# DLRM top half: embedding lookup, pairwise dot products, three-layer MLP

A Trainium2 kernel in raw Bass, and a series of changes to it. Each change is traced through the code, then its result is given.

A batch of 512 samples is handled as four tiles of 128, each sample having 27 feature vectors of width 128. Most tables are read by indirect DMA into `emb`, transposed on the tensor engine into one of two `feat_ps` banks and copied into `embT`. The features in `ONEHOT` reach `embT` through matmuls of a one-hot matrix with three bf16 parts of the table. Per tile, `gram` forms dot products from `embT`, the scalar and vector engines copy them into `z_sb`, `merge` selects the valid half, and three matmul layers produce the output. The scalar, vector and tensor bodies all walk the single list `STEPS`, and counting semaphores such as `feat_done`, `feat_out` and `gram_out` order the buffers between them.

## The inputs

The reference program's inputs, by name, type and shape:

~~~text
r_bottom_output: float32 [512, 128]
ids: int32 [512, 26]
tbl_0: float32 [125000, 128]
tbl_1: float32 [1000, 128]
tbl_2: float32 [1000, 128]
tbl_3: float32 [1000, 128]
tbl_4: float32 [1250, 128]
tbl_5: float32 [1000, 128]
tbl_6: float32 [12500, 128]
tbl_7: float32 [1000, 128]
tbl_8: float32 [12500, 128]
tbl_9: float32 [1250, 128]
tbl_10: float32 [1250, 128]
tbl_11: float32 [1250, 128]
tbl_12: float32 [12500, 128]
tbl_13: float32 [12500, 128]
tbl_14: float32 [12500, 128]
tbl_15: float32 [12500, 128]
tbl_16: float32 [1000, 128]
tbl_17: float32 [1250, 128]
tbl_18: float32 [1000, 128]
tbl_19: float32 [1000, 128]
tbl_20: float32 [1000, 128]
tbl_21: float32 [12500, 128]
tbl_22: float32 [1000, 128]
tbl_23: float32 [12500, 128]
tbl_24: float32 [1250, 128]
tbl_25: float32 [1250, 128]
W_top1: float32 [479, 512]
b_top1: float32 [512]
W_top2: float32 [512, 256]
b_top2: float32 [256]
W_top3: float32 [256, 1]
~~~

## The kernel

This version passes the check below.

~~~python
import concourse.bass as bass
from concourse import mybir
from contextlib import ExitStack
P = 128
B = 512
T = B // P
D = 128
NF = 27
FP = 32
NJ = 4
Q = P // NJ
HALF = NF // 2 + 1
NBLK = 4
TOP = NF - 1 - HALF
H1, H2 = 512, 256
C1, C2 = H1 // P, H2 // P
ONEHOT = [1, 2, 3, 5, 7, 16]
GATHER = [f for f in range(26) if f not in ONEHOT]
NO = len(ONEHOT)
NG = len(GATHER)
SLOTS = [0] + [f + 1 for f in GATHER] + [f + 1 for f in ONEHOT]
OR = 8
OP = 125
TB = 4
_CUTS = [*range(0, NG - 1, TB), NG, NG + 1] if NG % TB == 0 else [*range(0, NG, TB), NG, NG + 1]
BATCHES = list(zip(_CUTS[:-1], _CUTS[1:]))
NBT = len(BATCHES)
NBANK = 2
NTBL = 4
GH = 8
NH = Q // GH
def steps():
    hot = [("hot", i) for i in range(NO)]
    turn = [[("turn", t, n) for n in range(NBT)] for t in range(T)]
    out = hot[:2]
    for n, x in enumerate(hot[2:]):
        out += turn[0][n:n + 1] + [x]
    out += turn[0][NO - 2:]
    for t in range(T - 1):
        gram = [("gram", t, h) for h in range(NH)]
        l1, l2, l3 = ([(layer, t)] for layer in ("l1", "l2", "l3"))
        nxt = turn[t + 1]
        if t == 0:
            out += gram[:1] + nxt[:1] + gram[1:3] + nxt[1:2] + gram[3:] + nxt[2:3] + l1 + nxt[3:4] + l2 + nxt[4:] + l3
        else:
            out += gram[:3] + nxt[:1] + gram[3:] + nxt[1:2] + l1 + nxt[2:3] + l2 + nxt[3:4] + l3 + nxt[4:]
    t = T - 1
    return out + [("gram", t, h) for h in range(NH)] + [("l1", t), ("l2", t), ("l3", t)]
STEPS = steps()
FEATURES = [x for x in STEPS if x[0] in ("hot", "turn")]
TAKERS = ["act" if x[0] == "hot" or x[1] == 0 or x[2] % 2 == 0 else "dve" for x in FEATURES]
def column(s, row):
    c = s if s < row < s + HALF else s + HALF
    return c if row < NF and c < NF and c != row and s < HALF else None
def pair_place():
    places = []
    for a in range(FP // 8):
        for b in range(NBLK):
            for row in range(FP):
                c = column(NBLK * b + a, row)
                if c is not None:
                    i, j = sorted((SLOTS[row], SLOTS[c]))
                    places.append((FP * a + row, b, i * NF - i * (i + 1) // 2 + j - i - 1))
    return places
def tower(nc, bottom, ids, ids_t, tbls, w1p, w1b, b1, w2, b2, w3, out):
    fp32, bf16, fp16, i32 = (mybir.dt.float32, mybir.dt.bfloat16, mybir.dt.float16, mybir.dt.int32)
    ALU = mybir.AluOpType
    ACT = mybir.ActivationFunctionType
    ctx = ExitStack()
    with ctx:
        def sb(name, shape, dt=fp32):
            return ctx.enter_context(nc.sbuf_tensor(name, shape, dt))
        def ps(name, shape):
            return ctx.enter_context(nc.psum_tensor(name, shape, fp32))
        def sem(name):
            return ctx.enter_context(nc.semaphore(name))
        ident = sb("ident", [P, P])
        ids_sb = sb("ids_sb", [P, T, 26], i32)
        emb = sb("emb", [P, T, NG + 1, D])
        embT = sb("embT", [P, T, Q, NJ, FP])
        z_sb = sb("z_sb", [P, 2, 2, NBLK, NJ, Q])
        place_i = sb("place_i", [P, NBLK, NJ, GH], i32)
        place_f = sb("place_f", [P, NBLK, NJ, GH])
        other = sb("other", [P, NBLK, NJ, GH], i32)
        w1p_sb = sb("w1p_sb", [P, NBLK, H1])
        w1b_sb = sb("w1b_sb", [P, H1])
        w2_sb = sb("w2_sb", [P, C1, H2])
        w3_sb = sb("w3_sb", [P, C2])
        b1_sb = sb("b1_sb", [P, C1])
        b2_sb = sb("b2_sb", [P, C2])
        h1_sb = sb("h1_sb", [P, C1, P])
        h2_sb = sb("h2_sb", [P, C2, P])
        y_sb = sb("y_sb", [1, B])
        row_i = sb("row_i", [P, OR], i32)
        row_f = sb("row_f", [P, OR])
        tbl_sb = sb("tbl_sb", [P, NTBL, OR, D])
        rest_sb = sb("rest_sb", [P, 2, OR, D])
        low_sb = sb("low_sb", [P, 2, OR, D], bf16)
        ids_bc = sb("ids_bc", [P, NTBL, B], i32)
        ids_h = sb("ids_h", [P, 2, B], fp16)
        hot = sb("hot", [P, 2, OR, B], bf16)
        feat_ps = [ps(f"feat_ps{i}", [P, TB * P]) for i in range(NBANK)]
        gram_ps = [ps(f"gram_ps{i}", [P, GH, P]) for i in range(2)]
        low_ps = ps("low_ps", [P, 4, P])
        high_ps = ps("high_ps", [P, 4, P])
        h1_ps = [low_ps[:, 0, :], low_ps[:, 1, :], high_ps[:, 0, :], high_ps[:, 1, :]]
        h2_ps = [low_ps[:, 2, :], high_ps[:, 2, :]]
        y_ps = high_ps[0:1, 3, :]
        ids_in = sem("ids_in")
        bottom_in = sem("bottom_in")
        w1_in, w2_in, w3_in, bias_in = sem("w1_in"), sem("w2_in"), sem("w3_in"), sem("bias_in")
        tbl_in = [sem(f"tbl_in{i}") for i in range(NTBL)]
        idbc_in = [sem(f"idbc_in{i}") for i in range(NTBL)]
        gathered = [[sem(f"gathered{t}_{n}") for n in range(NBT)] for t in range(T)]
        const_set = sem("const_set")
        ident_zero = sem("ident_zero")
        place_set = sem("place_set")
        row_ready = sem("row_ready")
        pad_zero = sem("pad_zero")
        idh_ready = sem("idh_ready")
        rest_ready = sem("rest_ready")
        low_ready = sem("low_ready")
        hot_ready = sem("hot_ready")
        z_zero = sem("z_zero")
        place_ready = sem("place_ready")
        other_ready = sem("other_ready")
        z_ready = sem("z_ready")
        feat_done = sem("feat_done")
        feat_out = {"act": sem("feat_out_act"), "dve": sem("feat_out_dve")}
        gram_done = sem("gram_done")
        gram_out = {"act": sem("gram_out_act"), "dve": sem("gram_out_dve")}
        l1_done, l2_done, l3_done = sem("l1_done"), sem("l2_done"), sem("l3_done")
        h1_act, h1_dve, h2_act, h2_dve = sem("h1_act"), sem("h1_dve"), sem("h2_act"), sem("h2_dve")
        y_out = sem("y_out")
        stored = sem("stored")
        block = ctx.enter_context(nc.Block())
        def wait_hot(eng, i):
            eng.wait_ge(feat_done, FEATURES.index(("hot", i)) + 1)
        def wait_taken(eng, u):
            e = TAKERS[u]
            eng.wait_ge(feat_out[e], sum(TAKERS[v] == e for v in range(u + 1)))
        def wait_features(eng, t):
            last = max(FEATURES.index(("turn", t, NBT - 1)), FEATURES.index(("hot", NO - 1)))
            for e in ("act", "dve"):
                eng.wait_ge(feat_out[e], sum(TAKERS[v] == e for v in range(last + 1)))
        def take_feature(eng, copy, x):
            u = FEATURES.index(x)
            eng.wait_ge(feat_done, u + 1)
            bank = feat_ps[u % NBANK]
            if x[0] == "hot":
                src = bank[:].rearrange("p (j q t) -> p t j q", t=T, j=NJ)
                dst = embT[:, :, :, :, NG + 1 + x[1]].rearrange("p t q j -> p t j q")
            else:
                s0, s1 = BATCHES[x[2]]
                src = bank[:, 0:(s1 - s0) * P].rearrange("p (s j q) -> p j q s", s=s1 - s0, j=NJ)
                dst = embT[:, x[1], :, :, s0:s1].rearrange("p q j s -> p j q s")
            copy(dst, src).then_inc(feat_out[TAKERS[u]], 1)
        def take_gram(eng, copy, t, h, quadrants, who):
            n = t * NH + h
            eng.wait_ge(gram_done, n + 1)
            if n == 0:
                eng.wait_ge(z_zero, 1)
            if h == 0 and t >= 2:
                eng.wait_ge(l1_done, 2 * (t - 1))
            for j in quadrants:
                own = gram_ps[n % 2][FP * j:FP * (j + 1), :, FP * j:FP * (j + 1)]\
                    .rearrange("p q (w b a) -> p w b q a", w=2, a=4)
                for a in range(4):
                    nb = sum(NBLK * b + a < HALF for b in range(NBLK))
                    last = copy(z_sb[FP * a:FP * (a + 1), t % 2, :, 0:nb, j, h * GH:(h + 1) * GH],
                                own[:, :, 0:nb, :, a])
            last.then_inc(gram_out[who], 1)
        def merge(dve, t, h):
            n = t * NH + h
            for e in ("act", "dve"):
                dve.wait_ge(gram_out[e], n + 1)
            if n == 0:
                dve.wait_ge(other_ready, 1)
            part = z_sb[:, t % 2, :, :, :, h * GH:(h + 1) * GH]
            nc.vector.copy_predicated(part[:, 0], other[:], part[:, 1]).then_inc(z_ready, 1)
        def relu(eng, who, out, src, bias):
            if who == "act":
                return nc.scalar.activation(out, src, ACT.Relu, bias=bias)
            return nc.vector.tensor_scalar(out, src, bias, 0.0, ALU.add, ALU.max)
        def layer1_out(eng, who, t):
            first, done = (0, h1_act) if who == "act" else (2, h1_dve)
            if t == 0:
                eng.wait_ge(bias_in, 32)
            eng.wait_ge(l1_done, 2 * t + 1 + (who == "dve"))
            for c in (first, first + 1):
                last = relu(eng, who, h1_sb[:, c, :], h1_ps[c], b1_sb[:, c:c + 1])
            last.then_inc(done, 1)
        def layer2_out(eng, who, t):
            m, done = (0, h2_act) if who == "act" else (1, h2_dve)
            eng.wait_ge(l2_done, 2 * t + 1 + m)
            relu(eng, who, h2_sb[:, m, :], h2_ps[m], b2_sb[:, m:m + 1]).then_inc(done, 1)
        @block.sync
        def _(sp):
            def load_table(i):
                if i >= NTBL:
                    wait_hot(sp, i - NTBL)
                sp.dma_start(ids_bc[:, i % NTBL, :], ids_t[ONEHOT[i]:ONEHOT[i] + 1, :].to_broadcast([P, B]))\
                  .then_inc(idbc_in[i % NTBL], 16)
                sp.dma_start(tbl_sb[0:OP, i % NTBL, :, :],
                             tbls[ONEHOT[i]].rearrange("(p r) d -> p r d", r=OR)).then_inc(tbl_in[i % NTBL], 16)
            sp.dma_start(ids_sb[:], ids.rearrange("(p t) f -> p t f", p=P)).then_inc(ids_in, 16)
            load_table(0)
            load_table(1)
            sp.dma_start(emb[:, :, 0, :], bottom.rearrange("(p t) d -> p t d", p=P)).then_inc(bottom_in, 16)
            load_table(2)
            load_table(3)
            sp.dma_start(w1p_sb[:], w1p).then_inc(w1_in, 16)
            sp.dma_start(w1b_sb[:], w1b).then_inc(w1_in, 16)
            sp.dma_start(w2_sb[:], w2.rearrange("(k p) n -> p k n", p=P)).then_inc(w2_in, 16)
            with nc.allow_non_contiguous_dma(reason="a few hundred bias and W_top3 values"):
                sp.dma_start(b1_sb[:], b1.rearrange("(c p) -> p c", p=P)).then_inc(bias_in, 16)
                sp.dma_start(b2_sb[:], b2.rearrange("(c p) -> p c", p=P)).then_inc(bias_in, 16)
                sp.dma_start(w3_sb[:], w3.rearrange("(c p) o -> p (c o)", p=P)).then_inc(w3_in, 16)
            for i in range(NTBL, NO):
                load_table(i)
            sp.wait_ge(y_out, T)
            sp.dma_start(out.rearrange("b o -> o b"), y_sb[:]).then_inc(stored, 16)
            sp.wait_ge(stored, 16)
        @block.gpsimd
        def _(pool):
            pool.memset(ident[:], 0.0).then_inc(ident_zero, 1)
            pool.iota(row_i[:], pattern=[[1, OR]], base=0, channel_multiplier=OR).then_inc(const_set, 1)
            pool.iota(place_i[:], pattern=[[-NBLK, NBLK], [0, NJ], [0, GH]], base=0,
                      channel_multiplier=1).then_inc(place_set, 1)
            pool.wait_ge(ident_zero, 1)
            pool.affine_select(out=ident[:], in_=ident[:], compare_op=ALU.not_equal, fill=1.0, base=0,
                               pattern=[[-1, P]], channel_multiplier=1).then_inc(const_set, 1)
            pool.wait_ge(ids_in, 16)
            for t in range(T):
                for n, (s0, s1) in enumerate(BATCHES):
                    for s in range(max(s0, 1), s1):
                        f = GATHER[s - 1]
                        pool.indirect_dma_start(emb[:, t, s, :], None, tbls[f],
                                                bass.IndirectOffsetOnAxis(ids_sb[:, t, f:f + 1], 0))\
                            .then_inc(gathered[t][n], 16)
        @block.scalar
        def _(act):
            def cast_ids(i):
                act.wait_ge(idbc_in[i % NTBL], 16 * (i // NTBL + 1))
                if i >= 2:
                    act.wait_ge(hot_ready, OR * (i - 1))
                nc.scalar.copy(ids_h[0:OP, i % 2, :], ids_bc[0:OP, i % NTBL, :]).then_inc(idh_ready, 1)
            cast_ids(0)
            for x in STEPS:
                if x[0] == "hot" and x[1] + 1 < NO:
                    cast_ids(x[1] + 1)
                if x in FEATURES and TAKERS[FEATURES.index(x)] == "act":
                    take_feature(act, nc.scalar.copy, x)
                elif x[0] == "gram":
                    take_gram(act, nc.scalar.copy, x[1], x[2], (2, 3), "act")
                elif x[0] == "l1":
                    layer1_out(act, "act", x[1])
                elif x[0] == "l2":
                    layer2_out(act, "act", x[1])
                elif x[0] == "l3":
                    t = x[1]
                    act.wait_ge(l3_done, t + 1)
                    nc.scalar.copy(y_sb[:].rearrange("o (p t) -> o p t", t=T)[:, :, t], y_ps).then_inc(y_out, 1)
        @block.vector
        def _(dve):
            nc.vector.memset(z_sb[:].rearrange("p u w b j q -> p (u w b j q)"), 0.0).then_inc(z_zero, 1)
            dve.wait_ge(const_set, 2)
            nc.vector.tensor_copy(row_f[:], row_i[:]).then_inc(row_ready, 1)
            dve.wait_ge(row_ready, 1)
            for i in range(NO):
                b, a = i % 2, i % NTBL
                upper = tbl_sb[0:OP, a].bitcast(bf16).rearrange("p r (d w) -> p r d w", w=2)[:, :, :, 1]
                middle = rest_sb[0:OP, b].bitcast(bf16).rearrange("p r (d w) -> p r d w", w=2)[:, :, :, 1]
                dve.wait_ge(idh_ready, i + 1)
                if i >= 2:
                    wait_hot(dve, i - 2)
                for r in range(OR):
                    nc.vector.tensor_scalar(hot[0:OP, b, r, :], ids_h[0:OP, b, :], row_f[0:OP, r:r + 1],
                                            None, ALU.is_equal).then_inc(hot_ready, 1)
                dve.wait_ge(tbl_in[a], 16 * (i // NTBL + 1))
                nc.vector.tensor_tensor(rest_sb[0:OP, b], tbl_sb[0:OP, a], upper, ALU.subtract)\
                    .then_inc(rest_ready, 1)
                dve.wait_ge(rest_ready, i + 1)
                nc.vector.tensor_tensor(low_sb[0:OP, b], rest_sb[0:OP, b], middle, ALU.subtract)\
                    .then_inc(low_ready, 1)
                if i == 1:
                    nc.vector.memset(embT[:, :, :, :, NF:FP].rearrange("p t q j s -> p (t q j) s"), 0.0)\
                        .then_inc(pad_zero, 1)
                if i == 2:
                    dve.wait_ge(place_set, 1)
                    for a in range(4):
                        nc.vector.tensor_scalar(place_f[FP * a:FP * (a + 1)], place_i[FP * a:FP * (a + 1)],
                                                float(-FP * a - a - HALF // 2), None, ALU.add)\
                            .then_inc(place_ready, 1)
                    dve.wait_ge(place_ready, 4)
                    nc.vector.tensor_tensor(place_f[:], place_f[:], place_f[:], ALU.mult).then_inc(place_ready, 1)
                    dve.wait_ge(place_ready, 5)
                    nc.vector.tensor_scalar(other[:], place_f[:], float((HALF // 2 - 1) ** 2) + 0.5, None,
                                            ALU.is_gt).then_inc(other_ready, 1)
            for x in STEPS:
                if x in FEATURES and TAKERS[FEATURES.index(x)] == "dve":
                    take_feature(dve, nc.vector.tensor_copy, x)
                elif x[0] == "gram":
                    t = x[1]
                    take_gram(dve, nc.vector.tensor_copy, t, x[2], (0, 1), "dve")
                    merge(dve, t, x[2])
                elif x[0] == "l1":
                    layer1_out(dve, "dve", x[1])
                elif x[0] == "l2":
                    layer2_out(dve, "dve", x[1])
        @block.tensor
        def _(pe):
            def hot_table(i):
                b, a, u = i % 2, i % NTBL, FEATURES.index(("hot", i))
                upper = tbl_sb[0:OP, a].bitcast(bf16).rearrange("p r (d w) -> p r d w", w=2)[:, :, :, 1]
                middle = rest_sb[0:OP, b].bitcast(bf16).rearrange("p r (d w) -> p r d w", w=2)[:, :, :, 1]
                pe.wait_ge(tbl_in[a], 16 * (i // NTBL + 1))
                if u >= NBANK:
                    wait_taken(pe, u - NBANK)
                for r in range(OR):
                    pe.wait_ge(hot_ready, OR * i + r + 1)
                    nc.tensor.matmul(feat_ps[u % NBANK][:], upper[:, r, :], hot[0:OP, b, r, :],
                                     start=(r == 0), stop=False)
                pe.wait_ge(rest_ready, i + 1)
                for r in range(OR):
                    nc.tensor.matmul(feat_ps[u % NBANK][:], middle[:, r, :], hot[0:OP, b, r, :],
                                     start=False, stop=False)
                pe.wait_ge(low_ready, i + 1)
                for r in range(OR):
                    last = nc.tensor.matmul(feat_ps[u % NBANK][:], low_sb[0:OP, b, r, :], hot[0:OP, b, r, :],
                                            start=False, stop=(r == OR - 1))
                last.then_inc(feat_done, 1)
            def transposes(t, n):
                s0, s1 = BATCHES[n]
                u = FEATURES.index(("turn", t, n))
                if n == 0 and t == 0:
                    pe.wait_ge(bottom_in, 16)
                    pe.wait_ge(const_set, 2)
                pe.wait_ge(gathered[t][n], 16 * (s1 - max(s0, 1)))
                wait_taken(pe, u - NBANK)
                for s in range(s0, s1):
                    last = nc.tensor.transpose(feat_ps[u % NBANK][:, (s - s0) * P:(s - s0 + 1) * P],
                                               emb[:, t, s, :], ident[:])
                last.then_inc(feat_done, 1)
            def gram(t, h):
                if h == 0:
                    wait_features(pe, t)
                    if t == 0:
                        pe.wait_ge(pad_zero, 1)
                n = t * NH + h
                if n >= 2:
                    for who in ("act", "dve"):
                        pe.wait_ge(gram_out[who], n - 1)
                for g in range(GH):
                    q = h * GH + g
                    own = embT[:, t, q, :, :]
                    moving = bass.AP(own.tensor, own.offset, [own.ap[0], [FP, NJ], [HALF, 2], [1, 16]])
                    last = nc.tensor.matmul(
                        gram_ps[n % 2][:, g, :].rearrange("p (j w s) -> p j w s", j=NJ, w=2),
                        own.rearrange("p j s -> p (j s)"), moving, start=True, stop=True)
                last.then_inc(gram_done, 1)
            def layer1(t):
                if t == 0:
                    pe.wait_ge(w1_in, 32)
                else:
                    pe.wait_ge(y_out, t)
                for c in range(C1):
                    nc.tensor.matmul(h1_ps[c].rearrange("p (j q) -> p j q", j=NJ),
                                     w1b_sb[:, c * P:(c + 1) * P],
                                     embT[:, t, :, :, 0].rearrange("p q j -> p j q"),
                                     start=(c % 2 == 0), stop=False, skip_group_check=True)
                pe.wait_ge(z_ready, NH * (t + 1))
                for c in range(C1):
                    for b in range(NBLK):
                        rows = P if NBLK * b + 3 < HALF else FP * (HALF - NBLK * b)
                        last = nc.tensor.matmul(h1_ps[c], w1p_sb[0:rows, b, c * P:(c + 1) * P],
                                                z_sb[0:rows, t % 2, 0, b, :, :].rearrange("p j q -> p (j q)"),
                                                start=False, stop=(b == NBLK - 1), skip_group_check=True)
                    if c % 2:
                        last.then_inc(l1_done, 1)
            def layer2(t):
                if t == 0:
                    pe.wait_ge(w2_in, 16)
                pe.wait_ge(h1_act, t + 1)
                for m in range(C2):
                    for c in range(C1):
                        if m == 0 and c == 2:
                            pe.wait_ge(h1_dve, t + 1)
                        last = nc.tensor.matmul(h2_ps[m], w2_sb[:, c, m * P:(m + 1) * P], h1_sb[:, c, :],
                                                start=(c == 0), stop=(c == C1 - 1))
                    last.then_inc(l2_done, 1)
            def layer3(t):
                if t == 0:
                    pe.wait_ge(w3_in, 16)
                pe.wait_ge(h2_act, t + 1)
                pe.wait_ge(h2_dve, t + 1)
                for m in range(C2):
                    last = nc.tensor.matmul(y_ps, w3_sb[:, m:m + 1], h2_sb[:, m, :],
                                            start=(m == 0), stop=(m == C2 - 1))
                last.then_inc(l3_done, 1)
            for x in STEPS:
                if x[0] == "hot":
                    hot_table(x[1])
                elif x[0] == "turn":
                    transposes(x[1], x[2])
                elif x[0] == "gram":
                    gram(x[1], x[2])
                elif x[0] == "l1":
                    layer1(x[1])
                elif x[0] == "l2":
                    layer2(x[1])
                else:
                    layer3(x[1])
_TABLES = [f"tbl_{f}" for f in range(26)]
def kernel(**inputs):
    import numpy as _np
    import concourse.bacc as _bacc
    from concourse import mybir as _mybir
    from concourse.bass_utils import run_bass_kernel_spmd as _run
    nc = _bacc.Bacc("TRN2", target_bir_lowering=False, num_devices=1)
    pairs = NF * (NF - 1) // 2
    w1 = _np.asarray(inputs["W_top1"])
    ids = _np.asarray(inputs["ids"])
    w1_pairs = _np.zeros((P, NBLK, H1), w1.dtype)
    for part, block, row in pair_place():
        w1_pairs[part, block] = w1[row]
    laid = {
        "r_bottom_output": inputs["r_bottom_output"],
        "ids": ids,
        "ids_t": ids.T,
        **{name: inputs[name] for name in _TABLES},
        "w1_pairs": w1_pairs,
        "w1_bottom": w1[pairs:],
        "b_top1": inputs["b_top1"], "W_top2": inputs["W_top2"], "b_top2": inputs["b_top2"],
        "W_top3": inputs["W_top3"],
    }
    arrays, aps = {}, {}
    for name, a in laid.items():
        a = _np.ascontiguousarray(a)
        arrays[f"in_{name}_dram"] = a
        aps[name] = nc.dram_tensor(f"in_{name}_dram", a.shape, _mybir.dt.from_np(a.dtype),
                                   kind="ExternalInput").ap()
    out = nc.dram_tensor("out_0_dram", (B, 1), _mybir.dt.float32, kind="ExternalOutput").ap()
    tower(nc, aps["r_bottom_output"], aps["ids"], aps["ids_t"], [aps[n] for n in _TABLES],
          aps["w1_pairs"], aps["w1_bottom"], aps["b_top1"], aps["W_top2"], aps["b_top2"],
          aps["W_top3"], out)
    r = _run(nc, [arrays], core_ids=[0])
    return r.results[0]["out_0_dram"]
~~~

## The check

Each version is built for the chip and then run in the instruction-level simulator with its race detector on. The run must end, and the outputs must be finite and agree with the reference within bounds. A version can fail by a data race (a PSUM bank conflict among them), a semaphore race, a deadlock, NaN or inf, wrong values, a read of memory that it has not written, or a refusal by the build. The simulator fills memory that was never written with NaN and refuses most reads of bytes that still belong to an earlier tile.

## Change 1, to the kernel above

~~~diff
--- before.py
+++ after.py
@@ -14,7 +14,7 @@
 TOP = NF - 1 - HALF
 H1, H2 = 512, 256
 C1, C2 = H1 // P, H2 // P
-ONEHOT = [1, 2, 3, 5, 7, 16]
+ONEHOT = [1, 2, 3, 5, 7]
 GATHER = [f for f in range(26) if f not in ONEHOT]
 NO = len(ONEHOT)
 NG = len(GATHER)
@@ -22,7 +22,7 @@
 OR = 8
 OP = 125
 TB = 4
-_CUTS = [*range(0, NG - 1, TB), NG, NG + 1] if NG % TB == 0 else [*range(0, NG, TB), NG, NG + 1]
+_CUTS = [*range(0, NG - 1, TB), NG, NG + 1]
 BATCHES = list(zip(_CUTS[:-1], _CUTS[1:]))
 NBT = len(BATCHES)
 NBANK = 2
@@ -32,20 +32,20 @@
 def steps():
     hot = [("hot", i) for i in range(NO)]
     turn = [[("turn", t, n) for n in range(NBT)] for t in range(T)]
-    out = hot[:2]
-    for n, x in enumerate(hot[2:]):
-        out += turn[0][n:n + 1] + [x]
-    out += turn[0][NO - 2:]
-    for t in range(T - 1):
-        gram = [("gram", t, h) for h in range(NH)]
-        l1, l2, l3 = ([(layer, t)] for layer in ("l1", "l2", "l3"))
-        nxt = turn[t + 1]
-        if t == 0:
-            out += gram[:1] + nxt[:1] + gram[1:3] + nxt[1:2] + gram[3:] + nxt[2:3] + l1 + nxt[3:4] + l2 + nxt[4:] + l3
-        else:
-            out += gram[:3] + nxt[:1] + gram[3:] + nxt[1:2] + l1 + nxt[2:3] + l2 + nxt[3:4] + l3 + nxt[4:]
-    t = T - 1
-    return out + [("gram", t, h) for h in range(NH)] + [("l1", t), ("l2", t), ("l3", t)]
+    gram = [[("gram", t, h) for h in range(NH)] for t in range(T)]
+    out = list(hot)
+    for n, x in enumerate(turn[0]):
+        out.insert(out.index(hot[min(NO - 1, NO - 3 + n // 2)]) + (n >= 4), x) if n < 6 else out.append(x)
+    left = list(turn[1])
+    for x in gram[0]:
+        out += [x, left.pop(0)]
+    out += left
+    for x, y in zip(gram[1], [("l1", 0), ("l2", 0), ("l3", 0), None]):
+        out += [x, y] if y else [x]
+    out += turn[2][:3] + [("l1", 1)] + turn[2][3:4] + [("l2", 1)] + turn[2][4:]
+    out += gram[2][:1] + [("l3", 1)] + gram[2][1:]
+    out += turn[3][:3] + [("l1", 2)] + turn[3][3:4] + [("l2", 2)] + turn[3][4:5] + [("l3", 2)] + turn[3][5:]
+    return out + gram[3] + [("l1", 3), ("l2", 3), ("l3", 3)]
 STEPS = steps()
 FEATURES = [x for x in STEPS if x[0] in ("hot", "turn")]
 TAKERS = ["act" if x[0] == "hot" or x[1] == 0 or x[2] % 2 == 0 else "dve" for x in FEATURES]
@@ -148,7 +148,7 @@
             eng.wait_ge(feat_done, u + 1)
             bank = feat_ps[u % NBANK]
             if x[0] == "hot":
-                src = bank[:].rearrange("p (j q t) -> p t j q", t=T, j=NJ)
+                src = bank[:].rearrange("p (t j q) -> p t j q", t=T, j=NJ)
                 dst = embT[:, :, :, :, NG + 1 + x[1]].rearrange("p t q j -> p t j q")
             else:
                 s0, s1 = BATCHES[x[2]]
@@ -177,7 +177,9 @@
             if n == 0:
                 dve.wait_ge(other_ready, 1)
             part = z_sb[:, t % 2, :, :, :, h * GH:(h + 1) * GH]
-            nc.vector.copy_predicated(part[:, 0], other[:], part[:, 1]).then_inc(z_ready, 1)
+            for b in range(NBLK):
+                last = nc.vector.copy_predicated(part[:, 0, b], other[:, b], part[:, 1, b])
+            last.then_inc(z_ready, 1)
         def relu(eng, who, out, src, bias):
             if who == "act":
                 return nc.scalar.activation(out, src, ACT.Relu, bias=bias)
@@ -203,10 +205,9 @@
                   .then_inc(idbc_in[i % NTBL], 16)
                 sp.dma_start(tbl_sb[0:OP, i % NTBL, :, :],
                              tbls[ONEHOT[i]].rearrange("(p r) d -> p r d", r=OR)).then_inc(tbl_in[i % NTBL], 16)
-            sp.dma_start(ids_sb[:], ids.rearrange("(p t) f -> p t f", p=P)).then_inc(ids_in, 16)
             load_table(0)
             load_table(1)
-            sp.dma_start(emb[:, :, 0, :], bottom.rearrange("(p t) d -> p t d", p=P)).then_inc(bottom_in, 16)
+            sp.dma_start(emb[:, :, 0, :], bottom.rearrange("(t p) d -> p t d", p=P)).then_inc(bottom_in, 16)
             load_table(2)
             load_table(3)
             sp.dma_start(w1p_sb[:], w1p).then_inc(w1_in, 16)
@@ -240,6 +241,7 @@
                             .then_inc(gathered[t][n], 16)
         @block.scalar
         def _(act):
+            act.dma_start(ids_sb[:], ids.rearrange("(t p) f -> p t f", p=P)).then_inc(ids_in, 16)
             def cast_ids(i):
                 act.wait_ge(idbc_in[i % NTBL], 16 * (i // NTBL + 1))
                 if i >= 2:
@@ -260,7 +262,7 @@
                 elif x[0] == "l3":
                     t = x[1]
                     act.wait_ge(l3_done, t + 1)
-                    nc.scalar.copy(y_sb[:].rearrange("o (p t) -> o p t", t=T)[:, :, t], y_ps).then_inc(y_out, 1)
+                    nc.scalar.copy(y_sb[0:1, t * P:(t + 1) * P], y_ps).then_inc(y_out, 1)
         @block.vector
         def _(dve):
             nc.vector.memset(z_sb[:].rearrange("p u w b j q -> p (u w b j q)"), 0.0).then_inc(z_zero, 1)
~~~

The change drops feature 16 from `ONEHOT`, recuts the gather batches, rewrites the order in `steps()`, reorders samples as t-major, splits the `copy_predicated` in `merge`, and moves the `ids_sb` load to the scalar queue. Two things are to be checked: whether every batch in `BATCHES` fits the `TB * P` columns of a `feat_ps` bank, and whether `wait_features` at t = 0 covers every copy into `embT` that `gram` reads.

With five one-hot features `NG` is 21, so `_CUTS = [*range(0, NG - 1, TB), NG, NG + 1]` gives 0, 4, 8, 12, 16, 21, 22. The fifth of the six batches is (16, 21): five slots of 128 columns. Each `feat_ps` tensor is `[P, TB * P]`, 512 columns, which the PSUM page of the Trainium skill gives as one whole bank of fp32. The step ("turn", 0, 4) belongs to "act" because `x[1] == 0`. While the scalar body is built, `take_feature` forms `bank[:, 0:(s1 - s0) * P]` with an end of 640 on a dimension of 512, so the operand lies outside the tensor.

`out.insert` puts batch 4 right after hot 4, then batch 5 at that same position, so batch 5 has index 9 and batch 4 index 10. `wait_features` takes the `max` of 9 and 8 (hot 4) and waits for 10 increments, while the copy of slots 16 to 20 is the eleventh. That second fault shows only when the kernel runs, and the slice stops the build before that.

Verdict: the build refuses it.

Result: the version was refused by the build.

~~~text
IndexError: slice (Some(0), Some(640), None) for dimension 1 is out of range [0, 512] for [128, 512]
  line 446, in kernel: tower(nc, aps["r_bottom_output"], aps["ids"], aps["ids_t"], [aps[n] for n in _TABLES],
  line 242, in tower: @block.scalar
  line 255, in _: take_feature(act, nc.scalar.copy, x)
  line 155, in take_feature: src = bank[:, 0:(s1 - s0) * P].rearrange("p (s j q) -> p j q s", s=s1 - s0, j=NJ)
~~~

## Change 2, to the kernel above

~~~diff
--- before.py
+++ after.py
@@ -22,7 +22,7 @@
 OR = 8
 OP = 125
 TB = 4
-_CUTS = [*range(0, NG - 1, TB), NG, NG + 1] if NG % TB == 0 else [*range(0, NG, TB), NG, NG + 1]
+_CUTS = [*range(0, NG, TB), NG, NG + 1]
 BATCHES = list(zip(_CUTS[:-1], _CUTS[1:]))
 NBT = len(BATCHES)
 NBANK = 2
@@ -32,18 +32,15 @@
 def steps():
     hot = [("hot", i) for i in range(NO)]
     turn = [[("turn", t, n) for n in range(NBT)] for t in range(T)]
-    out = hot[:2]
-    for n, x in enumerate(hot[2:]):
-        out += turn[0][n:n + 1] + [x]
-    out += turn[0][NO - 2:]
+    out = hot[:-3] + turn[0][:2] + hot[-3:-2] + turn[0][2:4] + hot[-2:-1] + turn[0][4:] + hot[-1:]
     for t in range(T - 1):
         gram = [("gram", t, h) for h in range(NH)]
         l1, l2, l3 = ([(layer, t)] for layer in ("l1", "l2", "l3"))
-        nxt = turn[t + 1]
-        if t == 0:
-            out += gram[:1] + nxt[:1] + gram[1:3] + nxt[1:2] + gram[3:] + nxt[2:3] + l1 + nxt[3:4] + l2 + nxt[4:] + l3
-        else:
-            out += gram[:3] + nxt[:1] + gram[3:] + nxt[1:2] + l1 + nxt[2:3] + l2 + nxt[3:4] + l3 + nxt[4:]
+        turns = [[x] for x in turn[t + 1][:4]] + [turn[t + 1][4:]]
+        order = {0: [gram[:1], turns[0], gram[1:3], turns[1], gram[3:], turns[2], l1, turns[3], l2, l3, turns[4]],
+                 1: [gram[:3], turns[0], gram[3:], turns[1], l1, turns[2], l2, l3, turns[3], turns[4]],
+                 2: [gram[:3], turns[0], gram[3:], turns[1], l1, turns[2], l2, l3, turns[3], turns[4]]}[t]
+        out += sum(order, [])
     t = T - 1
     return out + [("gram", t, h) for h in range(NH)] + [("l1", t), ("l2", t), ("l3", t)]
 STEPS = steps()
@@ -148,7 +145,7 @@
             eng.wait_ge(feat_done, u + 1)
             bank = feat_ps[u % NBANK]
             if x[0] == "hot":
-                src = bank[:].rearrange("p (j q t) -> p t j q", t=T, j=NJ)
+                src = bank[:].rearrange("p (t j q) -> p t j q", t=T, j=NJ)
                 dst = embT[:, :, :, :, NG + 1 + x[1]].rearrange("p t q j -> p t j q")
             else:
                 s0, s1 = BATCHES[x[2]]
@@ -177,7 +174,9 @@
             if n == 0:
                 dve.wait_ge(other_ready, 1)
             part = z_sb[:, t % 2, :, :, :, h * GH:(h + 1) * GH]
-            nc.vector.copy_predicated(part[:, 0], other[:], part[:, 1]).then_inc(z_ready, 1)
+            for b in range(NBLK):
+                last = nc.vector.copy_predicated(part[:, 0, b], other[:, b], part[:, 1, b])
+            last.then_inc(z_ready, 1)
         def relu(eng, who, out, src, bias):
             if who == "act":
                 return nc.scalar.activation(out, src, ACT.Relu, bias=bias)
@@ -203,10 +202,9 @@
                   .then_inc(idbc_in[i % NTBL], 16)
                 sp.dma_start(tbl_sb[0:OP, i % NTBL, :, :],
                              tbls[ONEHOT[i]].rearrange("(p r) d -> p r d", r=OR)).then_inc(tbl_in[i % NTBL], 16)
-            sp.dma_start(ids_sb[:], ids.rearrange("(p t) f -> p t f", p=P)).then_inc(ids_in, 16)
             load_table(0)
             load_table(1)
-            sp.dma_start(emb[:, :, 0, :], bottom.rearrange("(p t) d -> p t d", p=P)).then_inc(bottom_in, 16)
+            sp.dma_start(emb[:, :, 0, :], bottom.rearrange("(t p) d -> p t d", p=P)).then_inc(bottom_in, 16)
             load_table(2)
             load_table(3)
             sp.dma_start(w1p_sb[:], w1p).then_inc(w1_in, 16)
@@ -240,6 +238,7 @@
                             .then_inc(gathered[t][n], 16)
         @block.scalar
         def _(act):
+            act.dma_start(ids_sb[:], ids.rearrange("(t p) f -> p t f", p=P)).then_inc(ids_in, 16)
             def cast_ids(i):
                 act.wait_ge(idbc_in[i % NTBL], 16 * (i // NTBL + 1))
                 if i >= 2:
@@ -260,7 +259,7 @@
                 elif x[0] == "l3":
                     t = x[1]
                     act.wait_ge(l3_done, t + 1)
-                    nc.scalar.copy(y_sb[:].rearrange("o (p t) -> o p t", t=T)[:, :, t], y_ps).then_inc(y_out, 1)
+                    nc.scalar.copy(y_sb[0:1, t * P:(t + 1) * P], y_ps).then_inc(y_out, 1)
         @block.vector
         def _(dve):
             nc.vector.memset(z_sb[:].rearrange("p u w b j q -> p (u w b j q)"), 0.0).then_inc(z_zero, 1)
~~~

The change reorders samples as t-major, rewrites the order in `steps()`, splits the `copy_predicated` in `merge` into one per block, and moves the `ids_sb` load to the scalar queue. Two things are to be checked: whether `ids_sb`, `emb`, the one-hot copies into `embT` and `y_sb` all follow one sample order, and whether `wait_features` covers every copy into `embT` that `gram` reads.

`ids_sb` and slot 0 of `emb` are loaded with `(t p)`, so partition p of tile t holds sample 128t + p, and the gathers index with `ids_sb[:, t, f:f + 1]`. A transpose makes partition p column 32j + q of the bank, copied to `embT` at tile t, q, j. The one-hot bank keeps the 512 samples in batch order, and `"p (t j q) -> p t j q"` sends column 128t + 32j + q to that same place. The layers keep column 32j + q, and `y_sb[0:1, t * P:(t + 1) * P]` restores 128t + 32j + q.

`steps()` opens with hot 0 to 2, turns 0 and 1, hot 3, turns 2 and 3, hot 4, turns 4 and 5, hot 5, all taken by "act". The `max` in `wait_features` selects hot 5 at index 11, so `gram(0, 0)` waits for all 12 copies. Later tiles end with batch 5, and wait for 15, 18, 21 on act and 3, 6, 9 on dve. `merge` still raises `z_ready` once per (t, h), on the last of its four copies, which the vector engine's FIFO queue runs in order, matching `NH * (t + 1)`.

Verdict: it passes the check.

Result: the version passed the check.

## Change 3, on top of change 2

~~~diff
--- before.py
+++ after.py
@@ -14,7 +14,7 @@
 TOP = NF - 1 - HALF
 H1, H2 = 512, 256
 C1, C2 = H1 // P, H2 // P
-ONEHOT = [1, 2, 3, 5, 7, 16]
+ONEHOT = [1, 2, 3, 5, 7]
 GATHER = [f for f in range(26) if f not in ONEHOT]
 NO = len(ONEHOT)
 NG = len(GATHER)
@@ -22,7 +22,7 @@
 OR = 8
 OP = 125
 TB = 4
-_CUTS = [*range(0, NG, TB), NG, NG + 1]
+_CUTS = [*range(0, NG - 1, TB), NG, NG + 1]
 BATCHES = list(zip(_CUTS[:-1], _CUTS[1:]))
 NBT = len(BATCHES)
 NBANK = 2
~~~

The change moves feature 16 from the one-hot path to the gather path and ends the range in `_CUTS` at `NG - 1`. Two things are to be checked: whether every batch in `BATCHES` fits the `TB * P` columns of a `feat_ps` bank, and whether the order from `steps()` with five one-hot features gives every `wait_taken` in `transposes` a valid earlier feature.

Taking 16 out of `ONEHOT` makes `NG` 21 and `NO` 5. `range(0, NG - 1, TB)` is `range(0, 20, 4)`, which stops at 16, so `_CUTS` is 0, 4, 8, 12, 16, 21, 22. Batch 4 is then (16, 21), five slots, while `TB` is 4 and each `feat_ps` tensor has 4 × 128 = 512 columns. `TAKERS` gives ("turn", 0, 4) to "act" since `x[1] == 0`. As the scalar body is built, `take_feature` evaluates `src = bank[:, 0:(s1 - s0) * P]` with (21 - 16) × 128 = 640, which is 128 columns past the end of the tensor.

`steps()` opens with hot 0 and 1, turns 0 and 1, hot 2, turns 2 and 3, hot 3, turns 4 and 5, hot 4. The first transpose has u = 2, so `wait_taken(pe, u - NBANK)` starts at feature 0 and never goes negative. `wait_features` picks hot 4 at index 10 and covers all eleven copies. The order is valid, but the 640-column slice cannot be formed and the build stops there.

Verdict: the build refuses it.

Result: the version was refused by the build.

~~~text
IndexError: slice (Some(0), Some(640), None) for dimension 1 is out of range [0, 512] for [128, 512]
  line 443, in kernel: tower(nc, aps["r_bottom_output"], aps["ids"], aps["ids_t"], [aps[n] for n in _TABLES],
  line 239, in tower: @block.scalar
  line 252, in _: take_feature(act, nc.scalar.copy, x)
  line 152, in take_feature: src = bank[:, 0:(s1 - s0) * P].rearrange("p (s j q) -> p j q s", s=s1 - s0, j=NJ)
~~~

## Change 4, on top of change 2

This one passes the check and is taken as given; later changes start from it.

~~~diff
--- before.py
+++ after.py
@@ -14,7 +14,7 @@
 TOP = NF - 1 - HALF
 H1, H2 = 512, 256
 C1, C2 = H1 // P, H2 // P
-ONEHOT = [1, 2, 3, 5, 7, 16]
+ONEHOT = [1, 2, 3, 5, 7, 16, 18]
 GATHER = [f for f in range(26) if f not in ONEHOT]
 NO = len(ONEHOT)
 NG = len(GATHER)
@@ -22,7 +22,7 @@
 OR = 8
 OP = 125
 TB = 4
-_CUTS = [*range(0, NG, TB), NG, NG + 1]
+_CUTS = list(range(0, NG, TB)) + [NG, NG + 1]
 BATCHES = list(zip(_CUTS[:-1], _CUTS[1:]))
 NBT = len(BATCHES)
 NBANK = 2
@@ -32,17 +32,23 @@
 def steps():
     hot = [("hot", i) for i in range(NO)]
     turn = [[("turn", t, n) for n in range(NBT)] for t in range(T)]
-    out = hot[:-3] + turn[0][:2] + hot[-3:-2] + turn[0][2:4] + hot[-2:-1] + turn[0][4:] + hot[-1:]
-    for t in range(T - 1):
-        gram = [("gram", t, h) for h in range(NH)]
-        l1, l2, l3 = ([(layer, t)] for layer in ("l1", "l2", "l3"))
-        turns = [[x] for x in turn[t + 1][:4]] + [turn[t + 1][4:]]
-        order = {0: [gram[:1], turns[0], gram[1:3], turns[1], gram[3:], turns[2], l1, turns[3], l2, l3, turns[4]],
-                 1: [gram[:3], turns[0], gram[3:], turns[1], l1, turns[2], l2, l3, turns[3], turns[4]],
-                 2: [gram[:3], turns[0], gram[3:], turns[1], l1, turns[2], l2, l3, turns[3], turns[4]]}[t]
-        out += sum(order, [])
-    t = T - 1
-    return out + [("gram", t, h) for h in range(NH)] + [("l1", t), ("l2", t), ("l3", t)]
+    gram = [[("gram", t, h) for h in range(NH)] for t in range(T)]
+    late = NO - 3
+    out = hot[:late]
+    left = list(turn[0])
+    for x in hot[late:]:
+        out += [left.pop(0), left.pop(0), x]
+    out += left
+    left = list(turn[1])
+    for x in gram[0]:
+        out += [x, left.pop(0)]
+    out += left
+    for x, y in zip(gram[1], [("l1", 0), ("l2", 0), ("l3", 0), None]):
+        out += [x, y] if y else [x]
+    out += [("l1", 1)] + turn[2][:-1] + [("l2", 1)] + turn[2][-1:]
+    out += gram[2][:1] + [("l3", 1)] + gram[2][1:]
+    out += turn[3][:3] + [("l1", 2)] + turn[3][3:4] + [("l2", 2)] + turn[3][4:5] + [("l3", 2)] + turn[3][5:]
+    return out + gram[3] + [("l1", 3), ("l2", 3), ("l3", 3)]
 STEPS = steps()
 FEATURES = [x for x in STEPS if x[0] in ("hot", "turn")]
 TAKERS = ["act" if x[0] == "hot" or x[1] == 0 or x[2] % 2 == 0 else "dve" for x in FEATURES]
~~~

## Change 5, on top of change 4

~~~diff
--- before.py
+++ after.py
@@ -14,7 +14,7 @@
 TOP = NF - 1 - HALF
 H1, H2 = 512, 256
 C1, C2 = H1 // P, H2 // P
-ONEHOT = [1, 2, 3, 5, 7, 16, 18]
+ONEHOT = [1, 2, 3, 5, 7, 16]
 GATHER = [f for f in range(26) if f not in ONEHOT]
 NO = len(ONEHOT)
 NG = len(GATHER)
@@ -22,7 +22,7 @@
 OR = 8
 OP = 125
 TB = 4
-_CUTS = list(range(0, NG, TB)) + [NG, NG + 1]
+_CUTS = [*range(0, NG - 1, TB), NG, NG + 1]
 BATCHES = list(zip(_CUTS[:-1], _CUTS[1:]))
 NBT = len(BATCHES)
 NBANK = 2
@@ -33,19 +33,16 @@
     hot = [("hot", i) for i in range(NO)]
     turn = [[("turn", t, n) for n in range(NBT)] for t in range(T)]
     gram = [[("gram", t, h) for h in range(NH)] for t in range(T)]
-    late = NO - 3
-    out = hot[:late]
-    left = list(turn[0])
-    for x in hot[late:]:
-        out += [left.pop(0), left.pop(0), x]
-    out += left
+    out = list(hot)
+    for n, x in enumerate(turn[0]):
+        out.insert(out.index(hot[min(NO - 1, NO - 3 + n // 2)]) + (n >= 4), x) if n < 6 else out.append(x)
     left = list(turn[1])
     for x in gram[0]:
         out += [x, left.pop(0)]
     out += left
     for x, y in zip(gram[1], [("l1", 0), ("l2", 0), ("l3", 0), None]):
         out += [x, y] if y else [x]
-    out += [("l1", 1)] + turn[2][:-1] + [("l2", 1)] + turn[2][-1:]
+    out += turn[2][:3] + [("l1", 1)] + turn[2][3:4] + [("l2", 1)] + turn[2][4:]
     out += gram[2][:1] + [("l3", 1)] + gram[2][1:]
     out += turn[3][:3] + [("l1", 2)] + turn[3][3:4] + [("l2", 2)] + turn[3][4:5] + [("l3", 2)] + turn[3][5:]
     return out + gram[3] + [("l1", 3), ("l2", 3), ("l3", 3)]
~~~

The change returns feature 18 to the gather path, ends the range in `_CUTS` at `NG - 1`, places the t = 0 transposes by `out.insert`, and moves layer 1 of t = 1 behind three transposes. Two things are to be checked: whether every batch in `BATCHES` fits a `feat_ps` bank, and whether `wait_features` at t = 0 covers every copy into `embT` that `gram` reads.

With six one-hot features `NG` is 20, and `range(0, NG - 1, TB)` yields 0, 4, 8, 12, 16, so `_CUTS` is 0, 4, 8, 12, 16, 20, 21. The widest of the six batches has four slots, 512 columns, and a `feat_ps` tensor has exactly `TB * P` = 512. Every batch fits.

For n = 4 and n = 5 the expression `hot[min(NO - 1, NO - 3 + n // 2)]` is hot 5 both times, with `(n >= 4)` adding one. Batch 4 goes in right behind hot 5, then batch 5 at that same position, pushing batch 4 back. `FEATURES` therefore has hot 5 at 9, batch 5 at 10, batch 4 at 11, all taken by "act". `wait_features` computes the `max` of 10 and 9, so `gram(0, 0)` waits for 11 increments. The copy of batch 4 needs `feat_done` at 12 and gives the twelfth increment, which no wait of `gram(0, 0)` requires. That copy alone writes slots 16 to 19 of tile 0 in `embT`; the first matmul reads all 32 slots and finds those four unwritten.

Verdict: it reads memory that it has not written, or goes out of bounds.

Result: the version read memory that it had not written, or went out of bounds.

~~~text
RuntimeError: Attempt to read data for sbuf tensor embT (id: 9) accessed memory that's partially uninitialized
~~~
